# A change to a kernel

A Trainium2 kernel in raw Bass. Each change is traced through the code before it is run; then its result is given, and at the end why.

## The inputs

From the reference program:

~~~python
kernel_name = 'mk_prb_d1_jaxref_r4_10bb3b'
~~~

The reference program's inputs, by name, type and shape:

~~~text
L0_attn_x: float32 [1, 4096, 256]
L0_attn_W_in: float32 [256, 768]
L0_attn_b_in: float32 [768]
L0_attn_k0: float32 [1, 256, 128]
L0_attn_k1: float32 [1, 256, 128]
L0_attn_gamma: float32 [256]
L0_attn_beta: float32 [256]
L0_attn_W_out: float32 [256, 256]
L0_attn_b_out: float32 [256]
L0_ffn_w_gate: int32 [768, 256]
L0_ffn_w_up: int32 [768, 256]
L0_ffn_w_down: int32 [256, 768]
~~~

## The kernel

This version passes the check below. Parts that the changes do not touch are left out, as marked.

~~~python
import math
from contextlib import ExitStack
import concourse.bass as bass
from concourse import mybir
P = 128
ALU = mybir.AluOpType
ACT = mybir.ActivationFunctionType
F32 = mybir.dt.float32
F16 = mybir.dt.float16
BF16 = mybir.dt.bfloat16
I32 = mybir.dt.int32
U32 = mybir.dt.uint32
AX = mybir.AxisListType
def hyena_ffn_kernel(nc, x, W_in, b_in, k0, k1, gamma, beta, W_out, b_out, w_gate, w_up, w_down, out):
    T, D = x.shape[1], x.shape[2]
    K = k0.shape[2]
    H = w_gate.shape[0]
    NB = T // P
    KD = D // P
    HB = H // P
    CG = 16
    CH = CG // 2
    NG = D // CG
    CR = 32
    NR = D // CR
# ... lines 26 to 46 stand in the diff
    def step_of(p, late, early):
        return min(b for b in range(LAST) if blocks_by(b, late, early) > p)
# ... lines 49 to 52 left out
    CHUNK = 512
    TPC = CHUNK // P
# ... lines 55 to 62 stand in the diff
    TINY = 1e-30
    EXPONENT = 0x7F800000
    XN_MAX = 16.0
    TOP = 2.0 ** 15
# ... lines 67 to 72 stand in the diff
    taps_seq = nc.dram_tensor("taps_seq", [2 * PER_V + K], F16, kind="Internal").ap()
    with ExitStack() as ctx:
        def sb(name, shape, dt=F32):
            return ctx.enter_context(nc.sbuf_tensor(name, shape, dt))
# ... lines 77 to 81 left out
        xT = sb("xT", [P, 4, T], F16)
        x1y2 = sb("x1y2", [P, D, NB])
        bands = sb("bands", [P, 2, CG, 2, W], F16)
# ... lines 85 to 92 stand in the diff
        hhl = sb("hhl", [P, 3, 2, CHUNK], F16)
        ybuf = sb("ybuf", [P, 4 * D])
        bias = sb("bias", [P, 3 * D])
        bout = sb("bout", [P, D])
        ident32 = sb("ident32", [P, P])
        stats = sb("stats", [P, 8, 6])
        mv = sb("mv", [P, NB, 2])
        lns = sb("lns", [P, 8, NB])
# ... lines 101 to 103 left out
        ones = sb("ones", [P, P])
        pmw = sb("pmw", [P, P])
        dgm = sb("dgm", [P, P])
# ... lines 107 to 111 left out
        ymax = sb("ymax", [P, NG, NB])
        gb_row = dgm[0:2 * KD, :]
        r1, r2, r1p, nmr, ls0, r2r = (lns[:, i, :] for i in range(6))
# ... lines 115 to 121 stand in the diff
            assert at[name] <= flat.shape[1]
            return flat[:, at[name] - n:at[name]]
        band_flat = [bands[:, v, :, :, :].rearrange("p c e w -> p (c e w)").bitcast(F32) for v in range(2)]
        vx_flat = [vx[:, s, :, :, :].rearrange("p i c b -> p (i c b)") for s in range(2)]
        vhl_flat = [vhl[:, s, :, :, :].rearrange("p e c b -> p (e c b)").bitcast(F32) for s in range(2)]
        hhl_flat = hhl[:, :, :, :].rearrange("p r e t -> p (r e t)").bitcast(F32)
# ... lines 128 to 139 stand in the diff
        ones16 = borrow("hh", hhl_flat, P // 2).bitcast(BF16)
        xr = sb("xr", [P, 4, 4, P], F16)
        conv_lo = xr[:, :, :, :].rearrange("p r i t -> p (r i t)").bitcast(F32)[:, 0:2 * CH * NB].rearrange("p (h c b) -> p h c b", h=2, b=NB)
# ... lines 143 to 148 left out
        x_bank = [bank_g, bank_u, bank_d[1]]
        w_bank = bank_d[0]
# ... lines 151 to 153 left out
        x_loaded = [sem(f"x_loaded{i}") for i in range(NBATCH)]
        win_loaded, gb_loaded, bin_loaded, bout_loaded = sem("win_loaded"), sem("gb_loaded"), sem("bin_loaded"), sem("bout_loaded")
        k_loaded, wout_loaded, int_loaded = sem("k_loaded"), sem("wout_loaded"), [sem(f"int_loaded{i}") for i in range(3)]
# ... lines 157 to 160 left out
        scl_ready, wgs_ready, wqh_ready, wql_ready, bias_ready = (
            sem("scl_ready"), [sem(f"wgs_ready{k}") for k in range(2)], sem("wqh_ready"), [sem(f"wql_ready{k}") for k in range(2)],
            sem("bias_ready"))
        kscale_ready, kpad_ready, kpad_stored = sem("kscale_ready"), sem("kpad_ready"), sem("kpad_stored")
        sdg_mm, sdg_ready = sem("sdg_mm"), sem("sdg_ready")
        half_stats, stats_ready, r_ready, r2_ready, r2r_ready = (
            sem("half_stats"), sem("stats_ready"), sem("r_ready"), sem("r2_ready"), sem("r2r_ready"))
# ... lines 168 to 170 left out
        pm_ready, pm_tp, rm_ready, max_mm = sem("pm_ready"), sem("pm_tp"), sem("rm_ready"), sem("max_mm")
        ffn_consts = sem("ffn_consts")
        flag_ready, sc_ready, unit_tp, unit_h, unit_l = sem("flag_ready"), sem("sc_ready"), sem("unit_tp"), sem("unit_h"), sem("unit_l")
        proj_mm, proj_ev, vx_ready, vh_ready, vl_ready = (
            sem("proj_mm"), sem("proj_ev"), sem("vx_ready"), sem("vh_ready"), sem("vl_ready"))
        res_ready, bout_added = sem("res_ready"), sem("bout_added")
# ... lines 177 to 184 left out
        st_ready, ysc_ready, y_tp, yh_ready, yl_ready, out_mm, out_ready = (
            sem("st_ready"), sem("ysc_ready"), sem("y_tp"), sem("yh_ready"), sem("yl_ready"), sem("out_mm"), sem("out_ready"))
        out_stored = sem("out_stored")
        def c(i, n=1):
            return cst[:, i:i + n]
        C_MAX, C_REC, C_POW, C_SC = 0, 3, 6, 9
        C_GS, C_HS, C_FS, C_T = 12, 13, 14, 15
        C_OP, C_OM, C_OS = 16, 17, 18
        def col(ap, i):
            return ap[:, i:i + 1]
        def pair_src(q):
# ... lines 196 to 209 stand in the diff
            return max(m for m in range(NBATCH) if CUTS[m] <= b)
        def banks_of(G):
            return None if G >= NG - 2 else NPB * (G // 2 + 1) + 2 * (G % 2)
        block = ctx.enter_context(nc.Block())
        @block.sync
        def _(sp):
            def load_x(m):
                s = slice(CUTS[m], CUTS[m + 1])
                sp.dma_start(res[:, s, :], x_v[:, s, :]).then_inc(x_loaded[m], 16)
            load_x(0)
            sp.dma_start(win[:, :, :], W_in.rearrange("(k p) n -> p k n", p=P)).then_inc(win_loaded, 16)
# ... lines 221 to 227 left out
            sp.dma_start(bout[:, :], bass.AP(b_out.tensor, b_out.offset, [[0, P], [1, D]])).then_inc(bout_loaded, 16)
            sp.dma_start(wout[:, :, :], W_out.rearrange("(k p) n -> p k n", p=P)).then_inc(wout_loaded, 16)
            sp.wait_ge(kpad_ready, 2)
            for h in range(KD):
                for v in range(2):
                    dst = bass.AP(taps_seq.tensor, taps_seq.offset + v * PER_V + h * P * 2 * W, [[2 * W, P], [1, 2 * W]])
                    sp.dma_start(dst, kpd[:, h, v, :, :].rearrange("p e w -> p (e w)")).then_inc(kpad_stored, 16)
            tail = bass.AP(taps_seq.tensor, taps_seq.offset + 2 * PER_V, [[K, 1], [1, K]])
            sp.dma_start(tail, kpd[0:1, 0, 0, 0, 0:K]).then_inc(kpad_stored, 16)
            sp.wait_ge(kpad_stored, 16 * 5)
            for G in range(NG):
                for v in range(2):
                    for h in range(2):
                        if G == 0 and v == 0:
# ... lines 242 to 250 stand in the diff
            SB = 4
            for i in range(NB // SB):
                sp.wait_ge(out_ready, SB * i + SB)
                sp.dma_start(out_v[:, SB * i:SB * (i + 1), :], res[:, SB * i:SB * (i + 1), :]).then_inc(out_stored, 16)
            sp.wait_ge(out_stored, 16 * (NB // SB))
        @block.tensor
        def _(pe):
            def mm(o, w, m, start, stop):
                return nc.tensor.matmul(o, w, m, start=start, stop=stop, skip_group_check=True)
            pe.wait_ge(consts_ready, 1)
            pe.wait_ge(gb_loaded, 32)
            nc.tensor.transpose(w_bank[:, 0:2 * KD], gb_row[:, :], ident32[0:2 * KD, 0:2 * KD]).then_inc(gb_tp, 1)
            pe.wait_ge(wsq_ready, 2)
            for i in range(2):
                for k in range(KD):
                    last = mm(bank_c[i][:, 0:half], ones16, wsq[:, k, i * half:(i + 1) * half], k == 0, k == KD - 1)
            last.then_inc(norm_mm, 1)
            def transpose_x(b):
# ... lines 269 to 277 stand in the diff
                last.then_inc(x_tp, 1)
# ... lines 279 to 297 left out
            def project(n, b):
# ... lines 299 to 301 left out
                for e, f in ((0, 0), (1, 0), (0, 1)):
                    for k in range(KD):
                        w = wq[:, f, k, :].rearrange("p (i c) -> p i c", i=3)[:, 0:3:2, r * CR:(r + 1) * CR]
                        last = mm(o, xT[:, 2 * e + k, b * P:(b + 1) * P], w, i == 0, i == 5)
# ... lines 306 to 320 stand in the diff
                        last = nc.tensor.transpose(pair_bank(q)[:, (2 * k + r) * P:(2 * k + r + 1) * P], src[:, r, k * P:(k + 1) * P], ident32[:, :])
                last.then_inc(unit_tp, 1)
            def beta_weights(part):
# ... lines 324 to 329 left out
                if k == 0 and i > 0:
                    pe.wait_ge(bias_ready, i)
# ... lines 332 to 340 left out
            def first_stage(b):
                if b < NB:
                    transpose_x(b)
                if b in BETA:
                    beta_weights(BETA.index(b))
                if b == SDG - 1:
                    scale_columns()
                if b == min(V_AT[0], X_AT[0]):
# ... lines 349 to 361 stand in the diff
                    if p > min(b, NB - 1) - 3:
                        pe.wait_ge(xl_ready, p + 1)
                    last = project(p // PB, p)
                    if p % PB == PB - 1:
# ... lines 366 to 379 stand in the diff
                        pe.wait_ge(free, n)
                    steps = [(e, f, k) for e, f in terms for k in range(KD)]
# ... lines 382 to 388 stand in the diff
                    down_part(n - 2, i - 8, general)
            def down_part(n, i, general):
                h = n % HB
                if i == 0:
                    pe.wait_ge(hh_ready, n + 1)
                    pe.wait_ge(hl_ready, n + 1)
                    if h == 0 and n > 0:
                        pe.wait_ge(folded, 2 * (n // HB))
                terms = [(0, 0), (1, 0)] + ([(0, 1)] if general else [])
                t = i // 2
# ... lines 399 to 405 stand in the diff
            def ffn_step(n, general):
                for i in range(16):
# ... lines 408 to 413 stand in the diff
                for i in range(8):
                    conv_channel(G, v, 2 * i)
                    conv_channel(G, v, 2 * i + 1)
# ... lines 417 to 424 stand in the diff
                            pe.wait_ge(proj_ev, m - 1)
                        last = project(m, PB * (m % NPB) + i % PB)
                        if i % PB == PB - 1:
                            last.then_inc(proj_mm, 1)
                    ffn_part(n, i, general)
            def conv_channel(G, v, i):
                r, g = divmod(G, 2)
                if i % CH == 0:
                    pe.wait_ge(band_loaded[v][i // CH], 16 * (G + 1))
# ... lines 434 to 446 left out
                src = vhl[:, r % 2, :, g * CG + i, :] if v == 0 else y1hl[:, :, i, :]
# ... lines 448 to 456 left out
            def find_wo_max():
                pe.wait_ge(proj_ev, NPB * NR - 1)
                pe.wait_ge(wo_max, 1)
                nc.tensor.transpose(bank_p[0][:, 0:P], pmw[:, :], ident32[:, :]).then_inc(wo_tp, 1)
# ... lines 461 to 487 stand in the diff
                    down_part(STEPS - 2, i, general)
                pe.wait_ge(wo_ready, 1)
                pe.wait_ge(y2_ready, 2 * NG)
# ... lines 491 to 505 left out
            def project_out(b):
# ... lines 507 to 510 left out
                elif b >= 2:
                    pe.wait_ge(folded, 2 * NCHUNK - 3 + b)
                o = o_bank[b % 4][:, 0:D]
                n = 0
                for e, f in ((0, 0), (1, 0), (0, 1)):
                    for k in range(KD):
# ... lines 517 to 524 stand in the diff
                body(False)
# ... lines 526 to 528 left out
        def _(act):
# ... lines 530 to 532 left out
            ):
                act.dma_start(dst, src).then_inc(s, 16)
# ... lines 535 to 560 left out
            def evict_x1(j):
                act.wait_ge(x1_mm, 2 * j + 2)
                for b in (2 * j, 2 * j + 1):
                    act.wait_ge(r2r_ready, batch_of(b) + 1)
# ... lines 565 to 571 left out
            def round_pair(q):
                if q == 0:
                    act.wait_ge(sc_ready, 1)
# ... lines 575 to 580 stand in the diff
                if b == WHI + 1:
# ... lines 582 to 592 left out
                        reverse_x(p)
# ... lines 594 to 604 stand in the diff
                nc.scalar.activation(sgh[:, n % 2, :], bank_g[:, :], ACT.Silu, scale=c(C_GS)).then_inc(sg_ready, 1)
            def round_h(n):
                act.wait_ge(h_ready, n + 1)
                if n >= 3:
                    act.wait_ge(down_mm, n - 2)
                nc.scalar.copy(hhl[:, n % 3, 0, :], sgh[:, n % 2, :]).then_inc(hh_ready, 1)
# ... lines 611 to 616 left out
            def round_y1(G, h):
                chans = slice(h * CH, (h + 1) * CH)
                act.wait_ge(y1_ready, 2 * G + h + 1)
# ... lines 620 to 633 stand in the diff
                else:
# ... lines 635 to 640 stand in the diff
                    round_y1(G, 1)
                else:
# ... lines 643 to 667 stand in the diff
                    act.wait_ge(y_tp, b - 3)
                nc.scalar.activation(ysc[:, b % 4, :], x1y2[:, :, b:b + 1].rearrange("p c o -> p (c o)"), ACT.Copy,
                                     scale=col(st[:, 0, :], b)).then_inc(ysc_ready, 1)
# ... lines 671 to 676 left out
            act.wait_ge(st_ready, 1)
# ... lines 678 to 685 left out
        def _(dve):
            chain = [0]
            def link(ins):
                chain[0] += 1
                ins.then_inc(dve_chain, 1)
                dve.wait_ge(dve_chain, chain[0])
            def power_of_two(dst, src, scale):
                link(nc.vector.tensor_scalar(dst, src, TINY, None, ALU.max))
                link(nc.vector.reciprocal(dst, dst))
                link(nc.vector.tensor_scalar(dst.bitcast(U32), dst.bitcast(U32), EXPONENT, None, ALU.bitwise_and))
                return nc.vector.tensor_scalar(dst, dst, scale, None, ALU.mult)
            def block_stats(first, last):
                for b in range(first, last):
                    if b in CUTS:
                        dve.wait_ge(x_loaded[batch_of(b)], 16)
                    ins = nc.vector.bn_stats(stats[:, b % 8, :], res[:, b, :])
                ins.then_inc(half_stats, 1)
            def aggregate(first, last, batches):
                dve.wait_ge(half_stats, batches)
                for b in range(first, last):
                    ins = nc.vector.bn_aggr(mv[:, b, :], stats[:, b % 8, :])
                    if b + 1 in CUTS:
                        ins.then_inc(stats_ready, 1)
            def normalise(b):
                dve.wait_ge(r_ready, batch_of(b) + 1)
                dve.wait_ge(x_tp, b - 3)
# ... lines 712 to 719 stand in the diff
            def evict_x1(j):
                dve.wait_ge(x1_mm, 2 * j + 2)
                dve.wait_ge(r2r_ready, batch_of(2 * j + 1) + 1)
# ... lines 723 to 726 left out
            def reverse_x(b):
                dve.wait_ge(xl_ready, b + 1)
                dve.wait_ge(x1_mm, b - 3)
                nc.vector.tensor_copy(xr[:, b % 4, :, ::-1], xT[:, :, b * P:(b + 1) * P]).then_inc(xrv_ready, 1)
# ... lines 731 to 737 left out
            def split_pair(q):
                dve.wait_ge(unit_h, q + 1)
                nc.vector.scalar_tensor_tensor(out=pair_dst(q, 1), in0=pair_bank(q)[:, :].rearrange("p (k t) -> p k t", k=2),
                                               scalar=pair_src(q)[1], in1=pair_dst(q, 0), op0=ALU.mult,
                                               op1=ALU.subtract).then_inc(unit_l, 1)
            def column_scales():
# ... lines 744 to 753 left out
                for k in range(KD):
                    nc.vector.scalar_tensor_tensor(out=wgm[:, k, :], in0=win[:, k, :], scalar=gb[:, 0, k:k + 1], in1=scl,
# ... lines 756 to 767 stand in the diff
                dve.wait_ge(wqh_ready, 1)
                nc.vector.tensor_tensor(wq[:, 1, 0, :], wgm[:, 0, :], wq[:, 0, 0, :], ALU.subtract).then_inc(wql_ready[0], 1)
            def input_bias(i):
                dve.wait_ge(beta_mm, i + 1)
                cols = slice(i * half, (i + 1) * half)
                nc.vector.tensor_tensor(bias[:, cols], w_bank[:, 0:half], scl[:, cols], ALU.mult).then_inc(bias_ready, 1)
            def weight_flag():
                dve.wait_ge(max_mm, 1)
                link(nc.vector.tensor_reduce(c(C_MAX, 3), w_bank[:, 0:9].rearrange("p (i t) -> p i t", t=3), AX.X, ALU.max))
                link(nc.vector.tensor_reduce(c(C_T), c(C_MAX, 3), AX.X, ALU.max))
                nc.vector.tensor_scalar(flag[:, :], c(C_T), EXACT, None, ALU.is_gt).then_inc(flag_ready, 1)
            def weight_scales():
                link(power_of_two(c(C_SC, 3), c(C_MAX, 3), TOP))
                link(nc.vector.tensor_scalar(c(C_SC, 3), c(C_SC, 3), 1.0, None, ALU.min))
                nc.vector.reciprocal(c(C_REC, 3), c(C_SC, 3)).then_inc(sc_ready, 1)
            def hidden_scale():
                dve.wait_ge(sc_ready, 1)
                nc.vector.tensor_scalar(c(C_GS), c(C_REC), 1.0 / 127.0, None, ALU.mult)
                link(nc.vector.tensor_tensor(c(C_T), c(C_MAX), c(C_MAX + 1), ALU.mult))
                link(nc.vector.tensor_tensor(c(C_T), c(C_T), c(C_SC + 1), ALU.mult))
                link(nc.vector.tensor_scalar(c(C_T), c(C_T), XN_MAX ** 4 * D / 127.0, None, ALU.mult))
                link(power_of_two(c(C_HS), c(C_T), TOP))
            def fold_scale():
                link(nc.vector.reciprocal(c(C_FS), c(C_HS)))
# ... lines 792 to 797 stand in the diff
            nc.vector.tensor_tensor(gnorm[:, 2, :], gnorm[:, 0, :], gnorm[:, 1, :], ALU.min)
# ... lines 799 to 807 left out
            for b in range(1, LAST):
# ... lines 809 to 833 left out
                if b == SDG:
                    dve.wait_ge(sdg_mm, 1)
                    nc.vector.tensor_copy(sdg[:, :], w_bank[:, 0:6]).then_inc(sdg_ready, 1)
                if b == KMAX:
                    dve.wait_ge(k_loaded, 64)
# ... lines 839 to 860 stand in the diff
                nc.vector.scalar_tensor_tensor(out=sgh[:, n % 2, :], in0=bank_u[:, :], scalar=c(C_HS), in1=sgh[:, n % 2, :],
                                               op0=ALU.mult, op1=ALU.mult).then_inc(h_ready, 1)
            def split_h(n):
                dve.wait_ge(hh_ready, n + 1)
                nc.vector.tensor_tensor(hhl[:, n % 3, 1, :], sgh[:, n % 2, :], hhl[:, n % 3, 0, :], ALU.subtract).then_inc(hl_ready, 1)
            def fold(chunk):
                dve.wait_ge(down_mm, HB * (chunk + 1))
                dve.wait_ge(bout_added, TPC * (chunk + 1))
                for a in range(2):
                    tiles = res[:, TPC * chunk + 2 * a:TPC * chunk + 2 * a + 2, :].rearrange("p b d -> p (b d)")
                    nc.vector.scalar_tensor_tensor(out=tiles, in0=bank_d[a][:, :], scalar=c(C_FS), in1=tiles,
                                                   op0=ALU.mult, op1=ALU.add).then_inc(folded, 1)
# ... lines 873 to 899 left out
            def output_maxima():
                nc.vector.tensor_reduce(pmw[:, 0:1], wout[:, :, :].rearrange("p k n -> p (k n)"), AX.X, ALU.max,
                                        apply_absolute_value=True).then_inc(wo_max, 1)
            def diagonal_of_maxima():
                dve.wait_ge(wo_tp, 1)
                link(nc.vector.tensor_reduce(c(C_T), bank_p[0][:, 0:P], AX.X, ALU.max))
                nc.vector.tensor_scalar(dgm[:, 0:4], ident32[:, 0:4], c(C_T), None, ALU.mult).then_inc(wo_rm, 1)
# ... lines 907 to 915 left out
                nc.vector.tensor_tensor(wo[:, 1, :, :], wout[:, :, :], wo[:, 0, :, :], ALU.subtract).then_inc(wo_ready, 1)
# ... lines 917 to 922 stand in the diff
                    link(token_max(G - 1))
                elif G > 0:
                    token_max(G - 1)
                add_halves(G, 0, 0)
                if G < NG - 2:
                    if n >= 0:
                        hidden(n)
                    add_halves(G, 0, 1)
# ... lines 931 to 938 stand in the diff
                    split_y1(G, 0)
                    split_y1(G, 1)
                else:
# ... lines 942 to 951 stand in the diff
                    split_h(n + 1)
                if G == NG - 8:
# ... lines 954 to 958 left out
                if G == NG - 2:
                    scale_output_weights()
# ... lines 961 to 986 stand in the diff
# ... lines 987 to 1001 left out
        def _(pool):
            chain = [0]
            def link(ins):
                chain[0] += 1
                ins.then_inc(pool_chain, 1)
                pool.wait_ge(pool_chain, chain[0])
# ... lines 1008 to 1027 left out
            def second_scales(m):
                s = slice(CUTS[m], CUTS[m + 1])
                var = mv[:, s, 1]
                half_power = minus_half[:, 0:s.stop - s.start]
                link(nc.gpsimd.tensor_tensor(ls0[:, s], var, r1[:, s], ALU.mult))
                link(nc.gpsimd.tensor_tensor(ls0[:, s], ls0[:, s], r1[:, s], ALU.mult))
                link(nc.gpsimd.tensor_scalar(ls0[:, s], ls0[:, s], EPS, None, ALU.add))
                nc.gpsimd.tensor_tensor(r2[:, s], ls0[:, s], half_power, ALU.pow).then_inc(r2_ready, 1)
# ... lines 1036 to 1038 left out
                nc.gpsimd.tensor_scalar(xn[:, b % 4, :], res[:, b, :], col(r1, b), col(nmr, b), ALU.mult, ALU.add).then_inc(xn_ready["P"], 1)
# ... lines 1040 to 1076 left out
            def residual(b):
                pool.wait_ge(xn_ready[NORM[b]], nth(NORM, b, NORM[b]))
                link(nc.gpsimd.tensor_scalar(res[:, b, :], res[:, b, :], col(r1p, b), col(nmr, b), ALU.mult, ALU.add))
                nc.gpsimd.tensor_tensor(res[:, b, :], res[:, b, :], bout[:, :], ALU.add).then_inc(bout_added, 1)
# ... lines 1081 to 1102 stand in the diff
                    round_taps()
# ... lines 1104 to 1111 left out
            pool.wait_ge(bout_loaded, 16)
# ... lines 1113 to 1120 stand in the diff
                pool.wait_ge(x1_biased, G + 1)
                nc.gpsimd.tensor_tensor(y1f[:, chans, :], y1f[:, chans, :], x1y2[:, G * CG + h * CH:G * CG + (h + 1) * CH, :],
                                        ALU.mult).then_inc(y1_ready, 1)
            def gate_2(G, h):
                r, g = divmod(G, 2)
                pool.wait_ge(c_added, 4 * G + 2 + h + 1)
                nc.gpsimd.tensor_tensor(x1y2[:, G * CG + h * CH:G * CG + (h + 1) * CH, :], y1f[:, h * CH:(h + 1) * CH, :],
                                        vx[:, r % 2, 1, g * CG + h * CH:g * CG + (h + 1) * CH, :], ALU.mult).then_inc(y2_ready, 1)
            for G in range(NG):
# ... lines 1130 to 1135 left out
                if banks_of(G) is not None:
                    add_bias(banks_of(G))
                    add_bias(banks_of(G) + 1)
                    split_v(banks_of(G))
# ... lines 1140 to 1145 stand in the diff
    import numpy as np
# ... lines 1147 to 1158 left out
~~~

## The check

Each version is built for the chip and then run in the instruction-level simulator with its race detector on. The run must end, and the outputs must be finite and agree with the reference within bounds. A version can fail by a data race, a semaphore race, a deadlock, NaN or inf, wrong values, a read of memory that it has not written, or a refusal by the build. The simulator fills memory that was never written with NaN and refuses most reads of bytes that still belong to an earlier tile.

## Change 1, to the kernel above

~~~diff
--- before.py
+++ after.py
@@ -26,21 +26,25 @@
     CUTS = (0, 4, 8, 16, 24, NB)
     V_LATE, V_EARLY = 6, 3
     X_LATE, X_EARLY = 5, 4
-    LAST = 46
-    FLIP = 3
+    LAST = 42
+    FLIPS = (6, 8, 12, 20, 28)
     NORM = "AAAAAAPAAPPPPPVPPPVPAPPPPVPPPVPP"
     REVERSE = "AAAAAVAAVAVAVAVAVVAAAAAAAAAAVVAA"
     X1 = "VAAAVAAVVVVVVVAV"
-    PAIR_AT = (22, 24, 28, 31, 35, 40, 41, 43, 44)
     STATS = {1: 1, 2: 2, 3: 1, 4: 4, 5: 1, 6: 2, 7: 1, 9: 3, 10: 2, 11: 1, 14: 4, 17: 2}
-    WHI, WLO, SDG, KMAX = 3, 3, 5, 6
+    WHI, WLO, PLO, SDG, KMAX = 3, 3, 3, 5, 6
     BETA, BIAS = (8, 9, 10, 12, 14, 16), (11, 16)
-    MAXIMA = (5, 8, 9, 10, 11, 12, 13, 14, 15)
-    FLAG = 20
-    SCALES_1, SCALES_2 = (5, 11, 20), (5, 17, 24)
+    SCALES_1, SCALES_2 = (5, 11, 20), (2, 3, 6, 17, 24)
+    INTS = 8
     TAPS = (7, 10, 11, 12, 15)
     ADD_BIAS, ROUND_V, SPLIT_V = (19, 20, 34, 37), (19, 23, 34, 37), (26, 28, 41)
-    FORK = 24
+    MAXIMA = (20, 22, 42, 43, 44, 45, 46, 47, 47)
+    FLAG_PE, FLAG_V = (48, 49), (49, 50, 51, 52)
+    PAIR_PE = (48, 48, 49, 50, 51, 51, 52, 52, 53)
+    PAIR_A = (51, 51, 52, 52, 53, 53, 54, 54, 55)
+    PAIR_V = (51, 51, 52, 52, 53, 53, 54, 54, 55)
+    RESIDUALS = (0, 1, 2, 3, 3, 3, 2, 2, 2, 2, 2, 2, 2, 2, 2, 0)
+    FORK = 1
     NBATCH = len(CUTS) - 1
     def blocks_by(b, late, early):
         return max(0, min(NB, 3 * (b - late + 1) // 2, b - early + 1))
@@ -55,8 +59,9 @@
     NCHUNK = T // CHUNK
     STEPS = NCHUNK * HB
     SG = STEPS // NG
-    LATE = 2
+    LATE = 5
     PAIRS = 3 * HB // 2
+    FOLD_AT = [HB * chunk + HB + 1 for chunk in range(NCHUNK - 1)]
     W = 2 * K
     PER_V = D * 2 * W
     EPS = 1e-5
@@ -67,6 +72,7 @@
     KTOP = 2.0 ** 8
     EXACT = 2048.0
     Y1_SCALE = 0.5 / (TOP * K * KTOP)
+    assert LATE % SG == 2 and LATE > SG * FORK
     assert K == P and NB == 32 and KD == 2 and HB == 6 and SG == 3 and NR == NCHUNK and XN_MAX ** 2 >= D
     x_v = x.rearrange("o (b p) d -> p (o b) d", p=P)
     out_v = out.rearrange("o (b p) d -> p (o b) d", p=P)
@@ -85,8 +91,8 @@
         vx = sb("vx", [P, 2, 2, CR, NB])
         vhl = sb("vhl", [P, 2, 2, CR, NB], F16)
         wq = sb("wq", [P, 2, KD, 3 * D], F16)
-        wgu = sb("wgu", [P, 2, KD, 2 * H], F16)
-        wd = sb("wd", [P, 2, HB, D], F16)
+        wgu = sb("wgu", [P, HB, 2, KD, 2 * P], F16)
+        wd = sb("wd", [P, HB // 2, 2, 2, D], F16)
         wo = sb("wo", [P, 2, KD, D], F16)
         wout = sb("wout", [P, KD, D])
         sgh = sb("sgh", [P, 2, CHUNK])
@@ -115,7 +121,7 @@
         y1f = ybuf[:, 0:2 * D].rearrange("p (c b) -> p c b", b=NB)
         y1hl = ybuf[:, 2 * D:4 * D].bitcast(F16).rearrange("p (e c b) -> p e c b", e=2, b=NB)
         xn = ybuf[:, :].rearrange("p (r d) -> p r d", d=D)
-        st = lns[:, 3:6, :]
+        st = lns[:, 4:7, :]
         at = {}
         def borrow(name, flat, n):
             at[name] = at.get(name, 0) + n
@@ -128,12 +134,12 @@
         win = borrow("b0", band_flat[0], KD * 3 * D).rearrange("p (k n) -> p k n", k=KD)
         wgm = borrow("b0", band_flat[0], KD * 3 * D).rearrange("p (k n) -> p k n", k=KD)
         tsq = borrow("b0", band_flat[0], 3 * D)
-        gu_f = borrow("b1", band_flat[1], 2 * HB * D).rearrange("p (u d) -> p u d", d=D)
+        gu_f = wgu[:, :, :, :, :].rearrange("p q e k t -> p (q e k t)").bitcast(F32).rearrange("p (u d) -> p u d", d=D)
         kin = borrow("b1", band_flat[1], KD * 2 * K).rearrange("p (h v t) -> p h v t", h=KD, v=2)
         wsq = borrow("x0", vx_flat[0], KD * 3 * D // 2).bitcast(BF16).rearrange("p (k n) -> p k n", k=KD)
         bbc = borrow("ym", ymax[:, :, :].rearrange("p g b -> p (g b)"), KD * P).rearrange("p (k n) -> p k n", k=KD)
         kpd = sgh[:, :, :].rearrange("p a t -> p (a t)").bitcast(F16).rearrange("p (h v e w) -> p h v e w", h=KD, v=2, e=2)
-        wd_f = borrow("x1", vx_flat[1], KD * H).rearrange("p (a h) -> p a h", a=KD)
+        wd_f = wd[:, :, :, :, :].rearrange("p j e u d -> p (j e u d)").bitcast(F32).rearrange("p (j a d) -> p j a d", a=KD, d=D)
         bin_row = borrow("h0", vhl_flat[0], 3 * D)
         scl = borrow("h1", vhl_flat[1], 3 * D)
         flip = borrow("hh", hhl_flat, P)
@@ -196,14 +202,13 @@
             if q < HB:
                 return gu_f[:, 2 * q:2 * q + 2, :], c(C_SC + q // (HB // 2))
             j = q - HB
-            return wd_f[:, :, j * D:(j + 1) * D], c(C_SC + 2)
+            return wd_f[:, j, :, :], c(C_SC + 2)
         def pair_bank(q):
-            return w_bank if PAIR_AT[q] <= NB else x_bank[q % 3]
+            return (*x_bank, w_bank)[q % 4]
         def pair_dst(q, e):
             if q < HB:
-                return wgu[:, e, :, 2 * q * P:2 * (q + 1) * P]
-            j = q - HB
-            return wd[:, e, 2 * j:2 * j + 2, :]
+                return wgu[:, q, e, :, :]
+            return wd[:, q - HB, e, :, :]
         def nth(table, b, who):
             return table[:b + 1].count(who)
         def batch_of(b):
@@ -242,9 +247,7 @@
                             for k in range(KD):
                                 sp.wait_ge(wql_ready[k], 1)
                             sp.wait_ge(bias_ready, 2)
-                        elif G == 0:
-                            sp.wait_ge(unit_tp, HB)
-                        else:
+                        elif G > 0:
                             sp.wait_ge(conv_mm[v], 2 * (G - 1) + h + 1)
                         src = bass.AP(taps_seq.tensor, taps_seq.offset + v * PER_V + (G * CG + h * CH) * 2 * W, [[1, P], [1, CH * 2 * W]])
                         sp.dma_start(bands[:, v, h * CH:(h + 1) * CH, :, :].rearrange("p c e w -> p (c e w)"), src).then_inc(band_loaded[v][h], 16)
@@ -269,9 +272,10 @@
                 pe.wait_ge(xn_ready[NORM[b]], nth(NORM, b, NORM[b]))
                 if b >= 3:
                     pe.wait_ge(xl_ready, b - 2)
-                if b - FLIP in CUTS:
-                    s = slice(b - FLIP, CUTS[batch_of(b - FLIP) + 1])
-                    pe.wait_ge(r2_ready, batch_of(b - FLIP) + 1)
+                if b in FLIPS:
+                    m = FLIPS.index(b)
+                    s = slice(CUTS[m], CUTS[m + 1])
+                    pe.wait_ge(r2_ready, m + 1)
                     mm(x_bank[b % 3][:, D:D + s.stop - s.start], flip, r2[:, s], True, True)
                 for k in range(KD):
                     last = nc.tensor.transpose(x_bank[b % 3][:, k * P:(k + 1) * P], xn[:, b % 4, k * P:(k + 1) * P], ident32[:, :])
@@ -306,15 +310,13 @@
                         i += 1
                 return last
             def transpose_pair(q):
-                if PAIR_AT[q] > NB:
+                if q == 0:
                     pe.wait_ge(xl_ready, NB)
-                    q_of_bank = q - len(x_bank)
-                    if PAIR_AT[q_of_bank] > NB:
-                        pe.wait_ge(unit_l, q_of_bank + 1)
-                elif q > 0:
-                    pe.wait_ge(unit_l, q)
-                else:
+                if q == 3:
                     pe.wait_ge(flag_ready, 1)
+                if q >= 4:
+                    pe.wait_ge(unit_l, q - 3)
+                pe.wait_ge(int_loaded[q // 3], 16 if q < 6 else 32)
                 src, _ = pair_src(q)
                 for k in range(2):
                     for r in range(2):
@@ -349,13 +351,6 @@
                     pe.wait_ge(wqh_ready, 2)
                     for k in range(KD):
                         pe.wait_ge(wql_ready[k], 1)
-                if b == FLAG - 3:
-                    pe.wait_ge(pm_ready, 1)
-                    pe.wait_ge(bias_ready, 2)
-                    nc.tensor.transpose(w_bank[:, 0:P], pmw[:, :], ident32[:, :]).then_inc(pm_tp, 1)
-                if b == FLAG - 1:
-                    pe.wait_ge(rm_ready, 1)
-                    mm(w_bank[:, 0:16], ones[:, :], dgm[:, 0:16], True, True).then_inc(max_mm, 1)
                 for p in range(blocks_by(b - 1, V_LATE, V_EARLY), blocks_by(b, V_LATE, V_EARLY)):
                     if p % PB == 0 and p // PB >= 2:
                         pe.wait_ge(proj_ev, p // PB - 1)
@@ -366,14 +361,27 @@
                         last.then_inc(proj_mm, 1)
                 for p in range(blocks_by(b - 1, X_LATE, X_EARLY), blocks_by(b, X_LATE, X_EARLY)):
                     project_x1(p)
-                if b in PAIR_AT:
-                    transpose_pair(PAIR_AT.index(b))
+                prepare(b)
+            def prepare(slot):
+                if slot == FLAG_PE[0]:
+                    pe.wait_ge(pm_ready, 1)
+                    pe.wait_ge(bias_ready, 2)
+                    nc.tensor.transpose(w_bank[:, 0:P], pmw[:, :], ident32[:, :]).then_inc(pm_tp, 1)
+                if slot == FLAG_PE[1]:
+                    pe.wait_ge(rm_ready, 1)
+                    mm(w_bank[:, 0:16], ones[:, :], dgm[:, 0:16], True, True).then_inc(max_mm, 1)
+                for q in range(PAIRS):
+                    if PAIR_PE[q] == slot:
+                        transpose_pair(q)
             def ffn_part(n, i, general):
                 if n < 0:
                     return
                 h = n % HB
                 tok = slice(n // HB * CHUNK, (n // HB + 1) * CHUNK)
                 terms = [(0, 0), (1, 0)] + ([(0, 1)] if general else [])
+                if n == 0 and i == 0:
+                    pe.wait_ge(unit_h, PAIRS)
+                    pe.wait_ge(unit_l, PAIRS)
                 if i < 8:
                     o, u, free, done = ((bank_g, h, sg_ready, gate_mm), (bank_u, HB + h, h_ready, up_mm))[i // 4]
                     if i % 4 == 0 and n > 0:
@@ -382,7 +390,7 @@
                     per = len(steps) / 4
                     for j in range(int(i % 4 * per), int((i % 4 + 1) * per)):
                         e, f, k = steps[j]
-                        last = mm(o[:, :], wgu[:, f, k, u * P:(u + 1) * P], xT[:, 2 * e + k, tok], j == 0, j == len(steps) - 1)
+                        last = mm(o[:, :], wgu[:, u // 2, f, k, (u % 2) * P:(u % 2 + 1) * P], xT[:, 2 * e + k, tok], j == 0, j == len(steps) - 1)
                     if i % 4 == 3:
                         last.then_inc(done, 1)
                 elif n >= 2:
@@ -399,7 +407,7 @@
                 o = bank_d[t // 2][:, (t % 2) * D:(t % 2 + 1) * D]
                 for j in ((0,) if i % 2 == 0 else range(1, len(terms))):
                     e, f = terms[j]
-                    last = mm(o, hhl[:, n % 3, e, t * P:(t + 1) * P], wd[:, f, h, :], h == 0 and j == 0 and t % 2 == 0,
+                    last = mm(o, hhl[:, n % 3, e, t * P:(t + 1) * P], wd[:, h // 2, f, h % 2, :], h == 0 and j == 0 and t % 2 == 0,
                               h == HB - 1 and j == len(terms) - 1)
                 if i == 7:
                     last.then_inc(down_mm, 1)
@@ -408,6 +416,8 @@
                     ffn_part(n, i, general)
             def convolve_beside(G, v, n, general):
                 for i in range(CG):
+                    if v == 1 and i == CH:
+                        prepare(LAST + 6 * G + 4)
                     conv_channel(G, v, i)
                     ffn_part(n, i, general)
             def convolve_ahead(G, v, n, general):
@@ -417,8 +427,11 @@
                     ffn_part(n, i, general)
                 for i in range(8, 16):
                     ffn_part(n, i, general)
-            def project_beside(banks, n, general):
+            def project_beside(G, n, general):
+                banks = banks_of(G)
                 for i in range(16):
+                    if i == 8:
+                        prepare(LAST + 6 * G + 2)
                     if banks is not None:
                         m = banks + i // PB
                         if i % PB == 0:
@@ -461,27 +474,32 @@
             def spread_wo_max():
                 pe.wait_ge(wo_rm, 1)
                 mm(bank_p[0][:, 0:4], ones[:, :], dgm[:, 0:4], True, True).then_inc(wo_all, 1)
+            def first_half(G, general):
+                n = SG * G - LATE
+                if G == NG - 2:
+                    find_wo_max()
+                prepare(LAST + 6 * G)
+                if G < NG - 2:
+                    convolve_beside(G, 0, n, general)
+                else:
+                    convolve_ahead(G, 0, n, general)
+                if G == NG - 2:
+                    spread_wo_max()
+                prepare(LAST + 6 * G + 1)
+            def second_half(G, general):
+                n = SG * G - LATE
+                project_beside(G, n + 1, general)
+                prepare(LAST + 6 * G + 3)
+                if G < NG - 1:
+                    convolve_beside(G, 1, n + 2, general)
+                else:
+                    convolve_ahead(G, 1, n + 2, general)
+                prepare(LAST + 6 * G + 5)
             def body(general):
-                for b in range(FORK, LAST):
-                    first_stage(b)
-                for G in range(NG):
-                    n = SG * G - LATE
-                    if G == NG - 2:
-                        find_wo_max()
-                    if G < NG - 2:
-                        convolve_beside(G, 0, n, general)
-                    else:
-                        convolve_ahead(G, 0, n, general)
-                    if G == NG - 2:
-                        spread_wo_max()
-                    project_beside(banks_of(G), n + 1, general)
-                    if G == 0:
-                        pe.wait_ge(unit_h, PAIRS)
-                        pe.wait_ge(unit_l, PAIRS)
-                    if G < NG - 1:
-                        convolve_beside(G, 1, n + 2, general)
-                    else:
-                        convolve_ahead(G, 1, n + 2, general)
+                second_half(FORK, general)
+                for G in range(FORK + 1, NG):
+                    first_half(G, general)
+                    second_half(G, general)
                 for n in range(STEPS - LATE, STEPS):
                     ffn_step(n, general)
                 for i in range(8):
@@ -517,8 +535,12 @@
                         last = mm(o, yT[:, b % 4, 2 * e + k, :], wo[:, f, k, :], n == 0, n == 5)
                         n += 1
                 last.then_inc(out_mm, 1)
-            for b in range(FORK):
+            for b in range(LAST):
                 first_stage(b)
+            for G in range(FORK):
+                first_half(G, None)
+                second_half(G, None)
+            first_half(FORK, None)
             pe.wait_ge(flag_ready, 1)
             general = pe.value_load(flag[0:1, 0:1], min_val=0, max_val=1)
             with pe.If(general < 1):
@@ -575,6 +597,10 @@
                 act.wait_ge(unit_tp, q + 1)
                 nc.scalar.activation(pair_dst(q, 0), pair_bank(q)[:, :].rearrange("p (k t) -> p k t", k=2), ACT.Copy,
                                      scale=pair_src(q)[1]).then_inc(unit_h, 1)
+            def prepare(slot):
+                for q in range(PAIRS):
+                    if PAIR_A[q] == slot:
+                        round_pair(q)
             normalise(0)
             normalise(1)
             for b in range(LAST):
@@ -594,11 +620,13 @@
                 for j in range(NB // 2):
                     if X_AT[2 * j + 1] + 1 == b and X1[j] == "A":
                         evict_x1(j)
-                if b in PAIR_AT:
-                    round_pair(PAIR_AT.index(b))
                 if b in ROUND_V:
                     round_v(ROUND_V.index(b))
+                prepare(b)
             def silu(n):
+                if n == 0:
+                    act.wait_ge(ffn_consts, 1)
+                    act.wait_ge(kpad_stored, 16 * 5)
                 act.wait_ge(gate_mm, n + 1)
                 if n >= 2:
                     act.wait_ge(hl_ready, n - 1)
@@ -620,14 +648,13 @@
                 if G > 0:
                     act.wait_ge(conv_mm[1], 2 * (G - 1) + h + 1)
                 nc.scalar.activation(y1hl[:, 0, chans, :], y1f[:, chans, :], ACT.Copy, scale=Y1_SCALE).then_inc(y1h_ready, 1)
-            act.wait_ge(ffn_consts, 1)
-            act.wait_ge(kpad_stored, 16 * 5)
             def ffn(n, ops):
                 for op in ops:
                     if n >= 0:
                         op(n)
             for G in range(NG):
                 n = SG * G - LATE
+                prepare(LAST + 6 * G)
                 if G < NG - 2:
                     ffn(n, [silu])
                     copy_lo(G, 0, 0)
@@ -635,6 +662,7 @@
                     copy_lo(G, 0, 0)
                     ffn(n, [silu])
                 copy_lo(G, 0, 1)
+                prepare(LAST + 6 * G + 1)
                 if G < NG - 2:
                     ffn(n, [round_h])
                     round_y1(G, 0)
@@ -643,25 +671,30 @@
                     round_y1(G, 0)
                     round_y1(G, 1)
                     ffn(n, [round_h])
+                prepare(LAST + 6 * G + 2)
                 ffn(n + 1, [silu, round_h])
                 if banks_of(G) is not None:
                     round_v(banks_of(G))
+                prepare(LAST + 6 * G + 3)
                 if G < NG - 1:
-                    silu(n + 2)
+                    ffn(n + 2, [silu])
                     copy_lo(G, 1, 0)
                 else:
                     copy_lo(G, 1, 0)
                     silu(n + 2)
                 if banks_of(G) is not None:
                     round_v(banks_of(G) + 1)
+                prepare(LAST + 6 * G + 4)
                 if G < NG - 1:
-                    round_h(n + 2)
+                    ffn(n + 2, [round_h])
                     copy_lo(G, 1, 1)
                 else:
                     copy_lo(G, 1, 1)
                     round_h(n + 2)
-            silu(STEPS - 2)
-            round_h(STEPS - 2)
+                prepare(LAST + 6 * G + 5)
+            for n in range(STEPS - LATE, STEPS - 1):
+                silu(n)
+                round_h(n)
             silu(STEPS - 1)
             def scale_y(b):
                 if b >= 4:
@@ -712,8 +745,9 @@
                 nc.vector.tensor_scalar(xn[:, b % 4, :], res[:, b, :], col(r1, b), col(nmr, b), ALU.mult, ALU.add).then_inc(xn_ready["V"], 1)
             def split_x(b):
                 dve.wait_ge(xh_ready, b + 1)
-                if b - FLIP in CUTS:
-                    s = slice(b - FLIP, CUTS[batch_of(b - FLIP) + 1])
+                if b in FLIPS:
+                    m = FLIPS.index(b)
+                    s = slice(CUTS[m], CUTS[m + 1])
                     nc.vector.tensor_copy(r2r[:, s], x_bank[b % 3][:, D:D + s.stop - s.start]).then_inc(r2r_ready, 1)
                 nc.vector.tensor_tensor(xT[:, KD:2 * KD, b * P:(b + 1) * P], x_bank[b % 3][:, 0:D].rearrange("p (k t) -> p k t", k=KD),
                                         xT[:, 0:KD, b * P:(b + 1) * P], ALU.subtract).then_inc(xl_ready, 1)
@@ -756,12 +790,9 @@
                                                    op0=ALU.mult, op1=ALU.mult).then_inc(wgs_ready[k], 1)
             def integer_max(i):
                 if i % 3 == 0:
-                    dve.wait_ge(int_loaded[i // 3], 16)
-                if i < 6:
-                    src = gu_f[:, 2 * i:2 * i + 2, :].rearrange("p u d -> p (u d)")
-                else:
-                    src = wd_f[:, :, (i - 6) * D:(i - 5) * D]
-                ins = nc.vector.tensor_reduce(pmw[:, i:i + 1], src, AX.X if i < 6 else AX.XY, ALU.max, apply_absolute_value=True)
+                    dve.wait_ge(int_loaded[i // 3], 16 if i < 6 else 32)
+                src, _ = pair_src(i)
+                ins = nc.vector.tensor_reduce(pmw[:, i:i + 1], src.rearrange("p r d -> p (r d)"), AX.X, ALU.max, apply_absolute_value=True)
                 if i == 8:
                     ins.then_inc(pm_ready, 1)
             def split_input_weights():
@@ -792,6 +823,24 @@
                 link(nc.vector.tensor_tensor(c(C_FS), c(C_FS), c(C_REC + 1), ALU.mult))
                 link(nc.vector.tensor_tensor(c(C_FS), c(C_FS), c(C_REC + 2), ALU.mult))
                 nc.vector.tensor_scalar(c(C_FS), c(C_FS), 1.0 / 127.0 / 127.0, None, ALU.mult).then_inc(ffn_consts, 1)
+            def prepare(slot):
+                for i in range(9):
+                    if MAXIMA[i] == slot:
+                        integer_max(i)
+                if slot == FLAG_V[0]:
+                    dve.wait_ge(pm_tp, 1)
+                    link(nc.vector.tensor_reduce(c(C_T), w_bank[:, 0:P], AX.X, ALU.max))
+                    nc.vector.tensor_scalar(dgm[:, 0:16], ident32[:, 0:16], c(C_T), None, ALU.mult).then_inc(rm_ready, 1)
+                if slot == FLAG_V[1]:
+                    weight_flag()
+                    weight_scales()
+                if slot == FLAG_V[2]:
+                    hidden_scale()
+                if slot == FLAG_V[3]:
+                    fold_scale()
+                for q in range(PAIRS):
+                    if PAIR_V[q] == slot:
+                        split_pair(q)
             dve.wait_ge(gb_tp, 1)
             link(nc.vector.tensor_copy(gb[:, :, :].rearrange("p i k -> p (i k)"), w_bank[:, 0:2 * KD]))
             link(nc.vector.scalar_tensor_tensor(out=gnorm[:, 0:2, :], in0=gb[:, :, :], scalar=-1.0, in1=gb[:, :, :], op0=ALU.mult, op1=ALU.max))
@@ -839,22 +888,7 @@
                     link(nc.vector.tensor_reduce(kmax[:, 0, :, :], kin[:, :, :, :], AX.X, ALU.max, apply_absolute_value=True))
                     power_of_two(kmax[:, 1, :, :].rearrange("p h v -> p (h v)"), kmax[:, 0, :, :].rearrange("p h v -> p (h v)"),
                                  KTOP).then_inc(kscale_ready, 1)
-                if b in MAXIMA:
-                    integer_max(MAXIMA.index(b))
-                if b == FLAG - 2:
-                    dve.wait_ge(pm_tp, 1)
-                    link(nc.vector.tensor_reduce(c(C_T), w_bank[:, 0:P], AX.X, ALU.max))
-                    nc.vector.tensor_scalar(dgm[:, 0:16], ident32[:, 0:16], c(C_T), None, ALU.mult).then_inc(rm_ready, 1)
-                if b == FLAG:
-                    weight_flag()
-                if b == FLAG + 1:
-                    weight_scales()
-                if b == FLAG + 4:
-                    hidden_scale()
-                if b == FLAG + 6:
-                    fold_scale()
-                if b - 1 in PAIR_AT:
-                    split_pair(PAIR_AT.index(b - 1))
+                prepare(b)
             def hidden(n):
                 dve.wait_ge(sg_ready, n + 1)
                 dve.wait_ge(up_mm, n + 1)
@@ -917,6 +951,7 @@
             earlier = stats[:, :, :].rearrange("p n s -> p (n s)")[:, 0:NB]
             for G in range(NG):
                 n = SG * G - LATE
+                prepare(LAST + 6 * G)
                 if G == NG - 2:
                     diagonal_of_maxima()
                 if G == NG - 1:
@@ -931,8 +966,9 @@
                 else:
                     add_halves(G, 0, 1)
                     hidden(n)
-                if G >= 3 and G % 2 == 1:
-                    fold((G - 3) // 2)
+                prepare(LAST + 6 * G + 1)
+                if n in FOLD_AT:
+                    fold(FOLD_AT.index(n))
                 if G < NG - 2:
                     if n >= 0:
                         split_h(n)
@@ -942,10 +978,12 @@
                     split_y1(G, 0)
                     split_y1(G, 1)
                     split_h(n)
+                prepare(LAST + 6 * G + 2)
                 if banks_of(G) is not None:
                     scale_bank(banks_of(G))
                 if n + 1 >= 0:
                     hidden(n + 1)
+                prepare(LAST + 6 * G + 3)
                 if banks_of(G) is not None:
                     scale_bank(banks_of(G) + 1)
                 if n + 1 >= 0:
@@ -961,26 +999,31 @@
                 if G == NG - 1:
                     split_output_weights()
                     nc.vector.tensor_reduce(earlier, ymax[:, 0:NG - 1, :].rearrange("p g b -> p b g"), AX.X, ALU.max)
+                prepare(LAST + 6 * G + 4)
                 add_halves(G, 1, 0)
                 if G < NG - 1:
-                    hidden(n + 2)
-                    split_h(n + 2)
+                    if n + 2 >= 0:
+                        hidden(n + 2)
+                        split_h(n + 2)
                     add_halves(G, 1, 1)
                 else:
                     add_halves(G, 1, 1)
                     hidden(n + 2)
+                prepare(LAST + 6 * G + 5)
             link(token_max(NG - 1))
-            split_h(STEPS - 3)
-            hidden(STEPS - 2)
-            dve.wait_ge(bout_added, NB)
-            link(nc.vector.tensor_tensor(st[:, 2, :], earlier, ymax[:, NG - 1, :], ALU.max))
-            link(power_of_two(st[:, 0, :], st[:, 2, :], TOP))
-            nc.vector.tensor_scalar(st[:, 1, :], st[:, 0, :], c(C_OS), None, ALU.mult).then_inc(st_ready, 1)
-            split_h(STEPS - 2)
-            hidden(STEPS - 1)
-            dve.wait_ge(st_ready, 1)
-            link(nc.vector.reciprocal(st[:, 1, :], st[:, 1, :]))
-            split_h(STEPS - 1)
+            split_h(STEPS - LATE - 1)
+            for n in range(STEPS - LATE, STEPS):
+                hidden(n)
+                if n == STEPS - LATE:
+                    link(nc.vector.tensor_tensor(st[:, 2, :], earlier, ymax[:, NG - 1, :], ALU.max))
+                    link(power_of_two(st[:, 0, :], st[:, 2, :], TOP))
+                    nc.vector.tensor_scalar(st[:, 1, :], st[:, 0, :], c(C_OS), None, ALU.mult).then_inc(st_ready, 1)
+                if n == STEPS - 1:
+                    dve.wait_ge(st_ready, 1)
+                    link(nc.vector.reciprocal(st[:, 1, :], st[:, 1, :]))
+                if n in FOLD_AT:
+                    fold(FOLD_AT.index(n))
+                split_h(n)
             def split_y(b):
                 dve.wait_ge(yh_ready, b + 1)
                 o = y_bank[b % 4][:, 0:D]
@@ -1081,22 +1124,24 @@
             def split_input_weights():
                 pool.wait_ge(wqh_ready, 2)
                 nc.gpsimd.tensor_tensor(wq[:, 1, 1, :], wgm[:, 1, :], wq[:, 0, 1, :], ALU.subtract).then_inc(wql_ready[1], 1)
-            pool.wait_ge(x_loaded[0], 16)
-            pool.dma_start(gu_f[:, 0:HB, :], w_gate.rearrange("(u p) d -> p u d", p=P)).then_inc(int_loaded[0], 16)
-            pool.dma_start(gu_f[:, HB:2 * HB, :], w_up.rearrange("(u p) d -> p u d", p=P)).then_inc(int_loaded[1], 16)
-            pool.dma_start(wd_f[:, :, :], w_down.rearrange("(a p) h -> p a h", p=P)).then_inc(int_loaded[2], 16)
+            def load_integers():
+                pool.dma_start(gu_f[:, 0:HB, :], w_gate.rearrange("(u p) d -> p u d", p=P)).then_inc(int_loaded[0], 16)
+                pool.dma_start(gu_f[:, HB:2 * HB, :], w_up.rearrange("(u p) d -> p u d", p=P)).then_inc(int_loaded[1], 16)
+                for a in range(KD):
+                    pool.dma_start(wd_f[:, :, a, :], w_down[a * P:(a + 1) * P, :].rearrange("p (j d) -> p j d", d=D)).then_inc(int_loaded[2], 16)
             first_scales(0)
             first_scales(1)
-            second_scales(0)
-            second_scales(1)
-            split_input_weights()
-            for b in range(4, LAST):
+            for b in range(2, LAST):
+                if b == INTS:
+                    load_integers()
                 if b in SCALES_1:
                     first_scales(SCALES_1.index(b) + 2)
                 if b + 2 < NB and NORM[b + 2] == "P":
                     normalise(b + 2)
                 if b in SCALES_2:
-                    second_scales(SCALES_2.index(b) + 2)
+                    second_scales(SCALES_2.index(b))
+                if b == PLO:
+                    split_input_weights()
                 if b in TAPS[:2]:
                     scale_taps(TAPS.index(b))
                 if b == TAPS[2]:
@@ -1113,8 +1158,8 @@
             link(nc.gpsimd.tensor_scalar(r1p, r1, 1.0, None, ALU.add))
             residual(0)
             def residuals_of(G):
-                first, n = (3 * G - 2, 3) if G < 4 else (2 * G + 2, 2)
-                return range(first, first + n) if 0 < G < NG - 1 else ()
+                first = 1 + sum(RESIDUALS[:G])
+                return range(first, first + RESIDUALS[G])
             def gate_1(G, h):
                 chans = slice(h * CH, (h + 1) * CH)
                 pool.wait_ge(c_added, 4 * G + h + 1)
@@ -1140,6 +1185,8 @@
                     split_v(banks_of(G) + 1)
                 gate_2(G, 0)
                 gate_2(G, 1)
+            for b in range(1 + sum(RESIDUALS), NB):
+                residual(b)
 _INS = ["L0_attn_x", "L0_attn_W_in", "L0_attn_b_in", "L0_attn_k0", "L0_attn_k1", "L0_attn_gamma", "L0_attn_beta",
         "L0_attn_W_out", "L0_attn_b_out", "L0_ffn_w_gate", "L0_ffn_w_up", "L0_ffn_w_down"]
 def kernel(**inputs):
~~~

### Trace

1. Hunks in order.
 - Schedule constants: LAST 46→42, FLIPS, PLO, INTS=8, and slot tables MAXIMA, FLAG_PE/V, PAIR_PE/A/V; RESIDUALS; FORK=1 now counts groups.
 - LATE 2→5; FOLD_AT.
 - wgu and wd get new shapes; gu_f and wd_f now alias wgu and wd instead of bands and vx.
 - st moves to lns rows 4:7.
 - pair_src, pair_bank (four banks by q % 4), pair_dst.
 - sync: the unit_tp wait before band 1 goes.
 - PE: FLIPS, transpose_pair waits, prepare, FFN indices, first_half/second_half, body.
 - ACT: prepare, guards on silu/round_h, tail loop.
 - DVE: FLIPS, integer_max, prepare, fold placement, tail.
 - Pool: load_integers, second_scales, residuals.

2. Sizes. wgu was 2·KD·2H fp16 with H=768: 2·2·1536=6144 elements; now 6·2·2·256=6144. wd was 2·6·256=3072; now 3·2·2·256=3072. As F32, gu_f has 3072 = 12·256 and wd_f has 1536 = 3·2·256. No growth.

3. In-place pairs: does pair_dst overwrite a source still needed? gu_f rows 2q, 2q+1 are F32 elements 512q to 512q+511, fp16 1024q to 1024q+1023. wgu[:, q] is 2·2·256=1024 fp16 at 1024q, the same bytes. wd[:, j] is 1024 fp16 and wd_f[:, j] is 512 F32, again the same bytes. The readers are integer_max(q) and transpose_pair(q). round_pair waits `act.wait_ge(unit_tp, q + 1)`, so the transposes have finished. The maxima precede pm_ready, pm_tp, rm_ready, max_mm, flag_ready and sc_ready; round_pair(0) waits sc_ready. split_pair reads PSUM and pair_dst(q,0), not the source. In-place holds.

4. PE order of the pairs against sc_ready. PE slot 48 is G=1 start: LAST+6·1=48. FLAG_PE[0]=48 issues the pmw transpose, then transpose_pair(0), (1). They write x_bank[0]=bank_g and x_bank[1]=bank_u; pair 2 writes bank_d[1] at 49 after max_mm; pair 3 writes w_bank (50) after flag_ready, which follows the DVE read of w_bank maxima. `weight_flag` reads w_bank before flag_ready through link. Pair q≥4 waits unit_l ≥ q-3, the split of the pair four earlier, same bank. ACT reads before DVE through unit_h. Closed.

5. Does w_bank carry beta/sdg content at slot 48? The pmw transpose waits bias_ready 2. SDG is at 5 and its copy precedes on DVE; input_bias follows it on the same in-order queue. The DVE read of pm transpose then max matmul is ordered by rm_ready. Closed.

6. Deadlock over the slots. Slots: LAST+6G+s: G=0 is 42..47, G=1 is 48..53, G=2 is 54..59.
 - DVE maxima: 20, 22, 42..47,47; pm_ready at 47, end of G=0.
 - PE 48: waits pm_ready. DVE at 48 is prepare with nothing; in G=0, do DVE add_halves need PE work only of G=0? Yes, issued before 48.
 - PE 49 (after first_half(1) convolution): waits rm_ready, made by DVE 49, which sits after DVE add_halves(1,0,*). Those need conv_mm of G=1 v=0, issued before PE 49. DVE 49 needs pm_tp from PE 48. No cycle.
 - DVE 49 prepare is placed after add_halves(G,0,1): LAST+6·1+1=49. FLAG_V[1]=50 weight_flag waits max_mm at PE 49.
 PE then leaves first_half(1), waits flag_ready and loads the flag. FORK=1: `first_half(FORK, None)` precedes it. flag_ready comes from DVE slot 50. Before it, DVE does split_y1(1, 0/1) needing y1h_ready from ACT, which needs y1_ready from Pool gate_1, needing c_added from G=1 first half. All lie behind PE work already issued.

7. PE slots after the flag. second_half(1): project_beside with prepare(LAST+6+2=50) at i=8: pair 3. prepare(51) pairs 4, 5; these need unit_l ≥1, 2. DVE splits 0, 1 at slot 51, ACT rounds 0, 1 at 51. ACT slot 51 is after round_v(banks_of(1)) and before copy_lo(1,1,0). banks_of(1)=NPB·1+2. round_v waits vx_ready from Pool add_bias(banks_of(1)), which follows DVE scale_bank(banks_of(1)), which waits proj_mm of that bank, issued in project_beside i<8 or i≥8. With PB=4 (NB/NPB, lines left out; i//PB with two banks suggests PB=8), the first bank completes by i=7 and the second at i=15, both before prepare(51). DVE slot 51 is after scale_bank(banks) and before scale_bank(banks+1). ACT 51 comes after round_v of the first bank. No cycle.
 prepare(52) on PE at i==CH of the v=1 convolution: pairs 6, 7 need unit_l 3, 4, that is DVE splits 2, 3 at slot 52, ACT rounds 2, 3 at slot 52. DVE slot 52 precedes add_halves(1,1,0); ACT 52 follows copy_lo(1,1,0) and round_v(banks+1). copy_lo(1,1,0) needs conv of the first CH channels, issued at i<8. Good. DVE 52 also runs `hidden_scale` at 51 and `fold_scale` at 52 after sc_ready, already issued at 50.
 PE 53: pair 8 needs unit_l 5, DVE split 4 at 53, ACT 53, after copy_lo(1,1,1) and add_halves(1,1,1). They need the v=1 convolution, already issued. Good.

8. Later slots: splits 6, 7 at 54 and 8 at 55. PE G=2: n = 3·2-5 = 1 for the first half? SG·G−LATE=1. For G=1, n=-2, so n+1=-1, n+2=0. Step 0 begins in second_half(1) convolve_beside(1,1,0): at i=0 `pe.wait_ge(unit_h, PAIRS)` with PAIRS=9. Here n+2 is 0 already at G=1, so the order of the wait against the remaining transposes needs a check.

9. Real numbers: STEPS = 8·6 = 48, NG = 16, SG = 3 (asserted). LATE=5 satisfies `LATE % SG == 2` and 5 > 3·1, so the assert passes. G=1: n = 3−5 = −2, n+1 = −1, n+2 = 0. second_half(1) runs project_beside(1, −1): ffn_part returns on n<0, prepare(50) issues pair 3. Then prepare(51) issues pairs 4 and 5. Pairs issued so far by PAIR_PE (48, 48, 49, 50, 51, 51): six. Next is `convolve_beside(G, 1, n + 2, general)` with n=0. At i=0: conv_channel, then ffn_part(0, 0), which meets `if n == 0 and i == 0: pe.wait_ge(unit_h, PAIRS)`, asking for 9.

10. Can unit_h reach 9? Its only printed increment is round_pair, which waits `unit_tp, q + 1`; unit_tp rises once per transpose_pair. Pairs 6 and 7 are issued by `prepare(LAST + 6 * G + 4)` = slot 52 at i == CH = 8 of this same loop, and pair 8 at slot 53 after it. Both lie behind the wait on the same PE queue. unit_tp stops at 6, so unit_h cannot pass 6 and PE never passes the wait. Both If branches share body(), so the flag value does not matter.

11. Does the other side also block? ACT at G=1 runs `ffn(n + 2, [silu])` before slot 52: silu(0) waits gate_mm 1, issued only by PE after the blocked wait. Thus ACT is stuck before rounding pairs 2 and 3 (slot 52), and unit_h stands at 2. PE had pair 4 and 5 waits of unit_l 1 and 2, met by slot 51, so PE does arrive at the blocked wait. A second, independent cycle.

12. Remaining places, briefly.
 - Pool residuals: RESIDUALS sums to 29, residual(0) plus 1..29, then the loop covers 30 and 31; NB=32 complete.
 - fold placement: FOLD_AT 7, 13, …, each ≡ 1 mod 3, equal to n at some G since n = 3G−5 ≡ 1; the last, 43, is in the tail loop 43..47. Chunk 7 is absent from FOLD_AT and its handling is in left-out lines.
 - st at lns rows 4:7 overlaps ls0 and r2r (rows 4, 5), which are read in the first stage only; written in the tail. The writer no longer waits bout_added for r1p and nmr (rows 2, 3), which st no longer touches.
 - int_loaded[2] gets two increments of 16, and both readers wait for 32. The Trainium skill's DMA page says only the full count means all data has landed, and 32 is the full count of the two.

13. Ranking: the wait for nine pairs ahead of the transposes of pairs 6 to 8 on one in-order queue is met on every schedule, in the first group after the fork. No earlier fault was found on the printed lines. The forecast is that the run stops with PE waiting on unit_h, ACT on gate_mm, and the other engines behind them.

Verdict before the run: it deadlocks (chance of passing: 3 in 100).

### Result

The version deadlocked.

~~~text
DeadlockException: Deadlock detected!
simulate(): machine quiescent with 16 timeline(s) still parked — deadlock:
  core 0 I-11274: parked on SemWait { wait: SyncWait { sync_type: semaphore, id: 182, ant_name: Some("gate_mm"), wait_mode: sem_ge_imm, wait_value: Some(1), wait_reg: None }, receive_overhead_ns: 8 }
  core 0 I-12393: parked on SemWait { wait: SyncWait { sync_type: semaphore, id: 161, ant_name: Some("unit_h"), wait_mode: sem_ge_imm, wait_value: Some(3), wait_reg: None }, receive_overhead_ns: 7 }
  core 0 I-1284: parked on SemWait { wait: SyncWait { sync_type: semaphore, id: 161, ant_name: Some("unit_h"), wait_mode: sem_ge_imm, wait_value: Some(9), wait_reg: None }, receive_overhead_ns: 12 }
  core 0 I-13371: parked on SemWait { wait: SyncWait { sync_type: semaphore, id: 166, ant_name: Some("vh_ready"), wait_mode: sem_ge_imm, wait_value: Some(8), wait_reg: None }, receive_overhead_ns: 35 }
[cut]
~~~

## Trying a fix

Steps 10 and 11 found this: the wait for `unit_h` 9 stands ahead of pairs 6 to 8, and `silu(0)` waits `gate_mm` 1 ahead of the round that would give `unit_h` 3. `LATE = 5` starts the steps too early. The repair must start them after slot 55; 8 keeps `LATE % SG == 2`.

~~~diff
--- before.py
+++ after.py
@@ -60,5 +60,5 @@
     STEPS = NCHUNK * HB
     SG = STEPS // NG
-    LATE = 5
+    LATE = 8
     PAIRS = 3 * HB // 2
     FOLD_AT = [HB * chunk + HB + 1 for chunk in range(NCHUNK - 1)]
~~~

Step 0 moves to the v = 1 convolution of G = 2, around slot 58, after the last round and split at slot 55. PE issues pair 8 at 53 without any FFN wait ahead. `FOLD_AT` stays congruent to n modulo 3: chunk 5 folds at G = 15, chunk 6 in the tail, which now runs steps 40 to 47. The negative steps are guarded. The remaining risk is a race or tail fault that the deadlock hid, perhaps at the moved `st` rows. Chance of passing: 76 in 100.

The patched version passed the check.

The run confirms the forecast: with `LATE = 8` the simulated check ends cleanly, though the patched version was not run on a chip. The patch cures the fault. It gives up overlap: the tail grows from five steps to eight. "The repair must start them after slot 55" is false: with `LATE = 5`, moving transposes and roundings to slot 51 or earlier, and splits to 52 or earlier, would also put all nine pairs ahead of the waits on the printed lines; that was not tried.

## Why change 1 failed

The rule comes from the code: a wait stops what follows it on its queue, so everything that feeds it has to stand ahead of it, and ahead of any work that depends on it on the other queues. Before the change the last entry of `PAIR_AT`, 44, lay below `LAST = 46`, so all nine transposes were issued before any group began. A chip, not run, would hang too: the Trainium skill's hang page lists unsatisfiable semaphore waits as a cause.

The trace in hindsight. The forecast of a deadlock was right, and steps 9 to 11 decided it.

Step 7 is false in "issued at i<8. Good": the wait for nine blocks at the first trip, after channel 0 only, and activation meets `silu(0)` before slot 52. Its "already issued. Good" for slot 53 fails in the same way, since that convolution loop never gets past its first trip. Steps 9 to 11 correct this.

Step 12 is false in "RESIDUALS sums to 29" and "the loop covers 30 and 31": the sum is 12 + 18 = 30, so the loop covers only 31; coverage stays complete. Its "which st no longer touches" is false for `r1p`: the old `st` covered rows 3 to 5, so of the two it touched only `nmr`.

Step 7 is also false in "With PB=4": 16 trips over two banks make PB 8, as its parenthesis says and its i=7 and i=15 assume. Step 6's account of `split_y1` rested on left-out lines. The second cycle of step 11 is absent from the patched version, where `silu(0)` follows slot 57 and the last pair is done at 55.

To carry over. When preparation is moved into slots interleaved with its consumer, find the consumer's first step from the lag constant, then check on every engine's queue that all slots feeding its wait come before that step.
